# A change to a kernel

A Trainium2 kernel in raw Bass. Each change is traced through the code before it is run; then its result is given, and at the end why.

## The inputs

From the reference program:

~~~python
kernel_name = 'mk_vit_tower_d1_tok_img256_r4_ca8fe8'
~~~

The reference program's inputs, by name, type and shape:

~~~text
x: float32 [16, 1, 224, 224]
L0_tok_W: float32 [64, 64]
L0_tok_b: float32 [64]
L0_attn_Wk: float32 [64, 64]
L0_attn_Wq: float32 [64, 64]
L0_attn_Wv: float32 [64, 64]
L0_attn_Wlr: float32 [64, 1]
L0_attn_blr: float32 [1]
L0_attn_Ws: float32 [2, 64, 64]
L0_attn_bs: float32 [2, 64]
L0_ffn_ln1_w: float32 [64]
L0_ffn_ln2_w: float32 [64]
L0_ffn_wq: float32 [64, 64]
L0_ffn_wk: float32 [32, 64]
L0_ffn_wv: float32 [32, 64]
L0_ffn_wo: float32 [64, 64]
L0_ffn_router_w: float32 [8, 64]
L0_ffn_w1: float32 [8, 170, 64]
L0_ffn_w2: float32 [8, 64, 170]
L0_ffn_w3: float32 [8, 170, 64]
~~~

## The kernel

This version passes the check below. Parts that the changes do not touch are left out, as marked.

~~~python
from contextlib import ExitStack
import numpy as np
import concourse.bass as bass
from concourse import mybir
F32 = mybir.dt.float32
F32R = mybir.dt.float32r
BF16 = mybir.dt.bfloat16
ALU = mybir.AluOpType
ACT = mybir.ActivationFunctionType
AX = mybir.AxisListType
IMAGES = 16
SIDE = 28
TOK = SIDE * SIDE
TP = 112
NT = TOK // TP
D = 64
PATCH = 8
NH, NKV, HD = 4, 2, 16
QK = (NH + NKV) * HD
# ... lines 20 to 30 left out
Q_ROWS = 96
# ... lines 32 to 37 left out
C_FOLD = C_DEN + 128
C_LOW64 = C_FOLD + 64
C_LOW32 = C_LOW64 + 1
C_MAXROW = C_LOW32 + 1
C_RANK = C_MAXROW + NH
C_HALF = C_RANK + NT * NE
C_ALL = C_HALF + NT
def shape_constants():
# ... lines 46 to 48 left out
    for out in range(3):
        for r in range(128):
            part, d = (r % 64) // 16, r % 16
            src = (out * 2 + r // 64) * HD + d
# ... lines 53 to 59 left out
    for r in range(128):
        c[32 * (r // 32) + HD, C_DEN + r // 32] = 1
    c[:, C_FOLD:C_FOLD + 64] = np.concatenate([np.eye(64), np.eye(64)])
    c[64:, C_LOW64] = -1
    c[32:64, C_LOW32] = -1
    for h in range(NH):
# ... lines 66 to 68 left out
    inv = 1.0 / 10000.0 ** (np.arange(0, HD, 2, dtype=np.float32) / HD)
    freqs = np.outer(np.arange(TOK, dtype=np.float32), inv)
    emb = np.concatenate([freqs, freqs], -1)
    sign = np.where(np.arange(HD) < HD // 2, -1, 1).astype(np.float32)
    cos = np.tile(np.cos(emb).T, (NH + NKV, 1))
    sin = np.tile((np.sin(emb) * sign).T, (NH + NKV, 1))
# ... lines 75 to 80 left out
        self.bank = bank
class Steps:
    def __init__(self, eng, sem):
        self.eng, self.sem, self.start, self.n, self.base = eng, sem, 0, 0, 0
    def round(self, i, per):
        self.n, self.base = 0, self.start + i * per
    def link(self, ins):
        self.n += 1
        ins.then_inc(self.sem, 1)
        self.eng.wait_ge(self.sem, self.base + self.n)
def vit_block(nc, A):
    ctx = ExitStack()
    with ctx:
# ... lines 94 to 98 left out
        rope = sb("rope", [QK, 2, TOK])
        sel = sb("sel", [128, 6, 128], F32R)
# ... lines 101 to 112 left out
        NA = 2 * QK + NKV * HD
# ... lines 114 to 124 left out
        wo = sb("wo", [128, D])
        hx_store = nc.dram_tensor("hx_store", (TP, IMAGES, 2 * NT * D), F32, kind="Internal").ap()
        gacc = sb("gacc", [D + 1, 2, D])
        gtmp = sb("gtmp", [D + 1, 2, D])
        pv = sb("pv", [128, TOK])
        patch = pv[0:D + 1, :]
# ... lines 131 to 144 left out
        h2_held, x2_held = sb("h2_held", [TP, NT, D]), sb("x2_held", [TP, NT, D])
        rest = sb("rest", [TP, NT, D])
        sq2 = sb("sq2", [TP, NT, D])
        st2 = sb("st2", [TP, 8, NT])
        xd2 = sb("xd2", [TP, NT, 2, D])
        xd = sb("xd", [TP, NT, 2, D])
        xh = sb("xh", [128, TOK], F32R)
        xs = sb("xs", [128, TOK], F32R)
        xm = sb("xm", [128, TOK], F32R)
        xmh = sb("xmh", [128, TOK], F32R)
        qk = sb("qk", [QK, TOK])
        qkh = sb("qkh", [QK, TOK], F32R)
        qkl = sb("qkl", [QK, TOK], F32R)
        qx = sb("qx", [Q_ROWS, NH, TOK], F32R)
        kx = sb("kx", [Q_ROWS, NKV, TOK], F32R)
        v1 = sb("v1", [TP, NT, NKV, 32])
        mx = sb("mx", [TP, NT, 32])
        pt = sb("pt", [128, 2, NH, TOK])
        mraw = pt[:].rearrange("p a h n -> p (a h n)")[:, 0:2 * PAIRS * PAIR_W]
        rden = sb("rden", [TP, NT, NH])
        ke2 = sb("ke2", [TP, NT, D + 2])
        yn = sb("yn", [128, TOK])
        qk_sin = yn[0:QK, :]
        rt = sb("rt", [TP, 8, NT, NE])
        wt = sb("wt", [TP, NT, 40])
        wth = xmh[0:40, :]
# ... lines 171 to 181 left out
        for s in range(2):
            hid = [hh[0:TP, k // 3, k % 3, :].rearrange("p (t f) -> p t f", f=D) for k in range(6)]
            IM.append(Image(
                patch=(patch, yn[0:D + 1, :])[s], hx_row=(hx_row, hx_b)[s],
                h=(h_in, hx_b[:, 0:NT * D].rearrange("p (t f) -> p t f", f=D))[s],
                x1=(x1, hx_b[:, NT * D:].rearrange("p (t f) -> p t f", f=D))[s],
                xt=(xt[:], cols(xd))[s], at=(at[:], cols(xd2))[s],
# ... lines 189 to 191 left out
                dz=(dz[:], rows(su, 1))[s], dz1=(dz1[:], rows(bw, 0))[s], st=(st, st2)[s], bank=4 * s))
        P = ctx.enter_context(nc.psum_tensor("P", [128, 8, BANK], F32))
        flat = P[:, :, :].rearrange("p b n -> p (b n)")
        def tiles(b):
            return P[0:TP, b, 0:NT * D].rearrange("p (t f) -> p t f", f=D)
        def tok_cols(c):
            t0, t1 = CHUNKS[c]
            return slice(t0 * TP, t1 * TP)
# ... lines 200 to 206 stand in the diff
            order, stages = stages[0], list(stages[1:])
            for which in order:
                next(stages[which], None)
# ... lines 210 to 244 stand in the diff
            sig1 keys_saved alr_ready si1_ready slope1_ready a1_ready values_read z2_ps sig2 si2_ready
            slope2_ready dz2_ready da_ps dz1_ready grad_ps dve_steps grads_summed pool_steps""".split()
        S1 = [{n: sem(f"{n}_{s}") for n in in_first} for s in range(2)]
        def first_pass(eng, image):
# ... lines 249 to 255 stand in the diff
                             (wk_t[:], A["wk_t"]), (wq_t[:], A["wq_t"]), (w1l_t[:], A["w1l_t"]), (ws[:], A["ws"]),
                             (wproj[:, 64:193], A["wproj"]), (wqproj[:, D:], A["wqp"]),
                             (araw[0:64, :], A["attnw"]), (araw[64:128, :], A["attnw"]),
# ... lines 259 to 261 left out
                             (w2[:], A["w2"]), (wo[:], A["wo"])):
                sp.dma_start(dst, src).then_inc(S["loaded"], 16)
            with sp.Fori(0, IMAGES // 2) as r:
# ... lines 265 to 272 left out
            for s in range(2):
                sp.wait_ge(S1[s]["hx_stored"], 16 * (IMAGES // 2) + 16)
# ... lines 275 to 279 left out
            def result_out(i):
                sp.wait_ge(S["out_ready"], i + 2)
# ... lines 282 to 284 left out
            with sp.Fori(0, IMAGES - 3) as i:
                result_out(i)
                hx_in(i + 3)
            for i in range(IMAGES - 3, IMAGES):
                result_out(i)
            sp.wait_ge(S["out_sent"], 16 * IMAGES + 16)
        N_LOADS = 19
        @block.gpsimd
        def _(pool):
            setting = Steps(pool, S["pool_set"])
            settings = [(v1[:], 0.0), (mx[:], 0.0), (wt[:], 0.0), (gacc[:], 0.0),
                        (kx[64:96, :, :].bitcast(F32), 1.0), (wproj[:, 193:194], 0.0),
                        (v1[:, :, :, HD:HD + 1], 1.0)]
# ... lines 298 to 305 left out
            def image(r, s):
# ... lines 307 to 310 left out
                for layer, (given, out, done) in enumerate((("si1_ready", m.sp1, "slope1_ready"),
# ... lines 312 to 314 left out
                    nc.gpsimd.tensor_tensor(out, m.si, m.sg, ALU.mult).then_inc(S["pool_steps"], 1)
                    nc.gpsimd.tensor_tensor(m.sq, m.si, m.sg, ALU.add).then_inc(S["pool_steps"], 1)
# ... lines 317 to 324 left out
            def memory(i):
# ... lines 326 to 330 left out
            def prepare(i):
                pool.wait_ge(S["xd_ps"], 2 * i + 1)
                pool.sem_inc(S["waited"], 1)
                nc.gpsimd.memset(qx[64:96, :, :].bitcast(F32), 0.0).then_inc(S["qx_zero"], 1)
                pool.wait_ge(S["qx_zero"], i + 1)
                yield
            def maxima(i):
                yield
            def scores(i):
                for n, (kb, q0, q1) in enumerate(PIECES):
                    if q0 == kb * TP:
                        for hp in range(2):
                            pool.wait_ge(S["exp_done"], i * 22 + 2 * n + hp + 1)
                            pool.sem_inc(S["waited"], 1)
                            d = pt[0:TP, kb % 2, 2 * hp:2 * hp + 2, kb * TP:(kb + 1) * TP]
                            nc.gpsimd.affine_select(out=d, in_=d, compare_op=ALU.is_ge, fill=0.0, base=0,
                                                    pattern=[[0, 2], [1, TP]], channel_multiplier=-1
# ... lines 348 to 361 stand in the diff
                        if p == 0:
                            pool.sem_inc(S["waited"], 1)
                            ins = nc.gpsimd.tensor_copy(zacc[:, cols], zz[:, g % 2, 0:w])
                        else:
                            ins = nc.gpsimd.tensor_tensor(zacc[:, cols], zacc[:, cols], zz[:, g % 2, 0:w], ALU.add)
                        ins.then_inc(S["z_added"], 1)
                        pool.wait_ge(S["z_added"], 8 * j + g + 1)
                    yield
            second_pass(pool, memory, prepare, maxima, scores, after, experts)
        @block.tensor
        def _(pe):
            mm = nc.tensor.matmul
            def transposes(src, rows, b, ready):
                pe.sem_inc(S["waited"], 1)
                for c, (t0, t1) in enumerate(CHUNKS):
                    for t in range(t0, t1):
                        last = nc.tensor.transpose(P[0:rows, b + c, (t - t0) * TP:(t - t0 + 1) * TP],
                                                   src(t), ident[0:TP, 0:TP])
                    last.then_inc(ready, 1)
            pe.wait_ge(S["loaded"], 16 * N_LOADS)
            pe.wait_ge(S["set_done"], 1)
            mm(P[0:D, 0, 0:D], wk_t[:], ws[0:D, 0, :], start=True, stop=True).then_inc(S["wz0_ps"], 1)
            pe.wait_ge(S["wproj_ready"], 1)
            def tiled(b, lhs, rhs, ready):
                for t in range(NT):
                    last = mm(P[0:TP, b, t * D:(t + 1) * D], lhs(t), rhs, start=True, stop=True)
                last.then_inc(ready, 1)
            def image(r, s):
# ... lines 390 to 394 left out
                tiled(b, lambda t: m.patch[:, tile(t)], tokw[:], S["h_ps"])
# ... lines 396 to 400 left out
                for t in range(NT):
                    o = b * BANK + t * 256
                    last = mm(flat[0:TP, o:o + 194], m.xt[:, tile(t)], wproj[:], start=True, stop=True)
# ... lines 404 to 409 left out
                tiled(b + 2, lambda t: m.at[:, tile(t)], ws[:, 1, :], S["z2_ps"])
# ... lines 411 to 413 left out
                for t in range(NT):
                    mm(P[0:D + 1, b + 3, 256 + D:256 + 2 * D], m.a1[:, t, 0:D + 1], m.dz[:, t, :],
# ... lines 416 to 418 left out
                tiled(b + 2, lambda t: m.xt[0:D, tile(t)], w1l_t[:], S["da_ps"])
# ... lines 420 to 422 left out
                for t in range(NT):
                    last = mm(P[0:D + 1, b + 3, 256:256 + D], m.ke[:, t, 0:D + 1], m.dz1[:, t, :],
# ... lines 425 to 429 left out
            mm(P[0:D, 0, 0:D], wq_t[:], nws[0:D, 0, :], start=True, stop=True).then_inc(S["wz_ps"], 1)
# ... lines 431 to 433 left out
            def turned(src):
                return lambda t: src[:, t, :, :].rearrange("p a f -> p (a f)")
            def memory(i):
# ... lines 437 to 440 left out
                for t in range(NT):
                    last = mm(flat[0:TP, 4 * BANK + t * 128:4 * BANK + t * 128 + 128], xt[:, t * TP:(t + 1) * TP],
# ... lines 443 to 449 left out
                tiled(4, lambda t: at[:, t * TP:(t + 1) * TP], nws[:, 1, :], S["pre_ps"])
                yield
                pe.wait_ge(S["z2_used"], i + 1)
                yield
            def prepare(i):
                pe.wait_ge(S["xd_ready"], i + 1)
                transposes(turned(xd), 128, 0, S["xd_ps"])
# ... lines 457 to 490 stand in the diff
                    for h in range(NH):
                        n = qt * NH + h
                        o = (n % 2) * BANK if qt < 4 else 0
                        if n >= 2:
                            pe.wait_ge(S["smax_read"], 28 * i + n - (1 if qt < 4 else 0))
                        keys = (qt + 1) * TP
                        for k0 in range(0, keys, BANK):
                            k1 = min(keys, k0 + BANK)
                            diag = max(k0, qt * TP)
                            mm(flat[0:TP, o + k0:o + k1], qx[:, h, qt * TP:keys], kx[:, h // 2, k0:k1],
                               start=True, stop=diag >= k1)
                            if diag < k1:
# ... lines 503 to 509 stand in the diff
                    for t in range(t0, t1):
                        last = mm(P[64:96, c, (t - t0) * TP:(t - t0 + 1) * TP], mx[:, t, :], ident[0:TP, 0:TP],
                                  start=True, stop=True)
# ... lines 513 to 515 left out
                def weights(n):
                    kb, q0, q1 = PIECES[n]
                    for hp in range(2):
# ... lines 519 to 521 left out
                        for j in range(2):
                            last = mm(P[0:TP, (m % 2) * 2 + j, 0:q1 - q0], kx[:, hp, kb * TP:(kb + 1) * TP],
                                      qx[:, 2 * hp + j, q0:q1], start=True, stop=True)
                        last.then_inc(S["st_ps"], 1)
                def values(n):
# ... lines 527 to 530 left out
                    c = q0 >= 448
                    for h in range(NH):
                        last = mm(P[32 * h:32 * h + 32, 6 + c, q0 - 448 * c:q1 - 448 * c], v1[:, kb, h // 2, :],
                                  pt[0:TP, kb % 2, h, q0:q1], start=(kb == 0), stop=(kb == (6 if c else 3)))
                    last.then_inc(S["pv_ps"], 1)
                weights(0)
                pe.wait_ge(S["out_ready"], i + 1)
                yield
                for n in range(1, len(PIECES) + 1):
                    if n < len(PIECES):
                        weights(n)
                    values(n - 1)
                    yield
# ... lines 544 to 564 stand in the diff
                    c, p, k = n // 12, n // 3 % 4, n % 3
                    m = TAIL_W if k == 2 else MAIN
                    for b, ready, freed in ((2, "h1_ps", "silu_done"), (4, "h3_ps", "hh_ready")):
# ... lines 568 to 570 left out
                        for w in (wmh, wml):
                            last = mm(P[0:m, b + n % 2, 0:width(c)], w[:, o:o + m], xm[:, tok_cols(c)],
                                      start=(w is wmh), stop=(w is wml))
                        last.then_inc(S[ready], 1)
                def down(g):
                    c, p = g // 4, g % 4
                    w = width(c)
                    if g >= 1:
                        pe.wait_ge(S["bw_saved"], 8 * j + g)
                    mm(P[:, 7, 0:w], selp[:, p, :], wts[:, tok_cols(c)], start=True,
# ... lines 581 to 584 left out
                    for e in range(2):
                        mm(P[64 * e:64 * e + 64, 6, 0:w], w2[:, 3 * p + e, :], hh[:, g % 2, e, 0:w], start=True,
                           stop=False)
                    for e in range(2):
# ... lines 589 to 608 stand in the diff
                pe.wait_ge(S["z_added"], 8 * j + 8)
                for t in range(NT):
                    last = mm(P[0:TP, 6, t * D:(t + 1) * D], zacc[:, t * TP:(t + 1) * TP],
# ... lines 612 to 614 left out
            second_pass(pe, memory, prepare, maxima, scores, after, experts)
        @block.scalar
        def _(act):
            copy = lambda out, in_: nc.scalar.activation(out, in_, ACT.Copy)
            def evacuate(dst, rows, b, ps, ready, i, per, n):
                for c in range(2):
                    act.wait_ge(S[ps], i * per + n + c)
                    copy(dst[0:rows, tok_cols(c)], P[0:rows, b + c, 0:width(c)]).then_inc(S[ready], 1)
            act.wait_ge(S["set_done"], 1)
            def image(r, s):
                m, S = IM[s], S1[s]
                b = m.bank
                def evacuate(dst, n):
                    for c in range(2):
                        act.wait_ge(S["xt_ps"], 6 * r + n + c)
                        copy(dst[0:D, tok_cols(c)], P[0:D, b + c, 0:width(c)]).then_inc(S["xt_ready"], 1)
                act.wait_ge(S["h_ps"], r + 1)
                act.wait_ge(S["hx_stored"], 16 * r + 16)
                copy(m.h, tiles(b)).then_inc(S["h_saved"], 1)
                yield
                evacuate(m.xt, 1)
# ... lines 636 to 642 left out
                evacuate(m.at, 3)
# ... lines 644 to 646 left out
                nc.scalar.activation(m.sg, tiles(b + 2), ACT.Sigmoid).then_inc(S["sig2"], 1)
                yield
                evacuate(m.xt, 5)
                yield
            first_pass(act, image)
            def memory(i):
                evacuate(xt, D, 4, "pre_ps", "ar_ready", i, 6, 1)
# ... lines 654 to 656 left out
                nc.scalar.activation(sg[:], zq[:, :, 0:D], ACT.Tanh, scale=0.5).then_inc(S["tanh_z"], 1)
                yield
                evacuate(at, D, 4, "pre_ps", "ar_ready", i, 6, 4)
                yield
                act.wait_ge(S["pre_ps"], 6 * i + 6)
                nc.scalar.activation(sg[:], tiles(4), ACT.Tanh, scale=0.5).then_inc(S["tanh_z2"], 1)
                yield
# ... lines 664 to 682 stand in the diff
                act.wait_ge(S["mxt_ps"], 2 * i + 1)
                for h in range(NH):
                    nc.scalar.activation(qx[64:96, h, tok_cols(0)], P[64:96, 0, 0:width(0)], ACT.Copy,
                                         scale=con[64:96, C_MAXROW + h:C_MAXROW + h + 1]
                                         ).then_inc(S["mrow_act"], 1)
                for n, (kb, q0, q1) in enumerate(PIECES):
                    if kb >= 2:
                        act.wait_ge(S["pv_ps"], 11 * i + first_piece(kb - 1))
                    for hp in range(2):
                        m = 2 * n + hp
                        act.wait_ge(S["st_ps"], 22 * i + m + 1)
                        b = (m % 2) * 2
                        nc.scalar.activation(pt[0:TP, kb % 2, 2 * hp:2 * hp + 2, q0:q1],
# ... lines 696 to 714 stand in the diff
                        act.wait_ge(S["h1_ps"], 24 * j + n + 1)
                        if n >= 2:
# ... lines 717 to 725 stand in the diff
                        if g >= 2:
                            act.wait_ge(S["z_ready"], 8 * j + g - 1)
                        copy(bw[:, g % 2, 0:w], P[:, 7, 0:w]).then_inc(S["bw_saved"], 1)
                    yield
            second_pass(act, memory, prepare, maxima, scores, after, experts)
        @block.vector
        def _(dve):
# ... lines 733 to 737 left out
            def mean_rstd(src, centre, var, rstd, n, link, st=st, sq=sq[:], xc=xc[:]):
                if centre:
                    link(V.reduce_sum(st[:, 0, :], src, axis=AX.X))
                    link(V.tensor_scalar(st[:, 1, :], st[:, 0, :], 1.0 / D, None, ALU.mult))
                    link(V.tensor_tensor(xc, src, over_tiles(st[:, 1, :]), ALU.subtract))
                    src = xc
                link(V.tensor_tensor(sq, src, src, ALU.mult))
                link(V.reduce_sum(st[:, 5, :], sq, axis=AX.X))
                V.tensor_scalar(st[:, 2, :], st[:, 5, :], 1.0 / D, EPS_LN if centre else EPS_RMS, ALU.mult,
                                ALU.add).then_inc(var, 1)
# ... lines 748 to 750 left out
            V.tensor_copy(sel[:], con[:, C_SELH:C_SELH + 768].rearrange("p (o r) -> p o r", o=6))
# ... lines 752 to 754 left out
            for raw, hi, lo, ln in ((araw, wah, wal, 0), (rraw, wrh, wrl, 1), (mraw, wmh, wml, 1)):
                link(V.tensor_scalar(raw[:], raw[:], lnw[:, ln:ln + 1], None, ALU.mult))
# ... lines 757 to 767 left out
            dve.sem_inc(S["out_ready"], 1)
            chains = [Steps(dve, S1[s]["dve_steps"]) for s in range(2)]
            def image(r, s):
                m, S = IM[s], S1[s]
                chains[s].round(r, D1)
# ... lines 773 to 776 left out
                V.tensor_tensor(m.x1, m.xc, over_tiles(m.st[:, 3, :]), ALU.mult).then_inc(S["x1_ready"], 1)
# ... lines 778 to 781 left out
                V.tensor_tensor(m.si, pr[:, :, 0:D], m.sg, ALU.mult).then_inc(S["si1_ready"], 1)
                dve.wait_ge(S["si1_ready"], r + 1)
                V.tensor_tensor(m.a1[:, :, 0:D], m.ke[:, :, 0:D], m.si, ALU.add).then_inc(S["a1_ready"], 1)
# ... lines 785 to 787 left out
                link(V.tensor_scalar(m.st[:, 6, :], m.st[:, 4, :], MAX_ALR * 2.0 / D, None, ALU.mult))
# ... lines 789 to 791 left out
                V.tensor_tensor(m.si, tiles(b + 2), m.sg, ALU.mult).then_inc(S["si2_ready"], 1)
                dve.wait_ge(S["si2_ready"], r + 1)
                link(V.tensor_tensor(m.xc, m.xc, m.si, ALU.add))
                link(V.tensor_tensor(m.dp, m.xc, over_tiles(m.st[:, 6, :]), ALU.mult))
                dve.wait_ge(S["slope2_ready"], r + 1)
                V.tensor_tensor(m.dz, m.dp, m.sp2, ALU.mult).then_inc(S["dz2_ready"], 1)
# ... lines 798 to 800 left out
                link(V.tensor_tensor(m.xc, tiles(b + 2), m.dp, ALU.add))
                V.tensor_tensor(m.dz1, m.xc, m.sp1, ALU.mult).then_inc(S["dz1_ready"], 1)
                yield
                dve.wait_ge(S["grad_ps"], r + 1)
                V.tensor_tensor(gacc[:], gacc[:], P[0:D + 1, b + 3, 256:256 + 2 * D].rearrange(
                    "p (l n) -> p l n", l=2), ALU.add).then_inc(S["grads_summed"], 1)
                dve.wait_ge(S["grads_summed"], r + 2)
                assert chains[s].n == D1, chains[s].n
                yield
            first_pass(dve, image)
            link(V.tensor_scalar(gtmp[:], gacc[:], -1.0, None, ALU.mult))
            link(V.tensor_tensor(gtmp[:], gacc[:], gtmp[:], ALU.max))
            link(V.tensor_scalar(gtmp[:], gtmp[:], EPS_ADAM, None, ALU.add))
            link(V.reciprocal(gtmp[:], gtmp[:]))
            link(V.tensor_tensor(gtmp[:], gacc[:], gtmp[:], ALU.mult))
            link(V.tensor_scalar(gtmp[:], gtmp[:], LR, None, ALU.mult))
            link(V.tensor_scalar(nws[:], ws[:], 1.0 - LR * WD, None, ALU.mult))
# ... lines 818 to 823 left out
            def normed(src, i, link, stats, squares, var, rstd, count, dup, ready):
                mean_rstd(src, False, S[var], S[rstd], count, link, stats, squares)
                V.tensor_tensor(dup[:], src.unsqueeze(2).broadcast_to([TP, NT, 2, D]),
                                stats[:, 3, :].unsqueeze(2).unsqueeze(3).broadcast_to([TP, NT, 2, D]),
                                ALU.mult).then_inc(S[ready], 1)
            def low_parts(dst, high, low, b, given, ready, i):
                r = dst.shape[0]
                for c in range(2):
                    dve.wait_ge(S[given], 2 * i + c + 1)
                    V.scalar_tensor_tensor(dst[:, tok_cols(c)], high[:, tok_cols(c)].bitcast(F32),
                                           con[0:r, low:low + 1], P[0:r, b + c, 0:width(c)], ALU.mult,
                                           ALU.add).then_inc(S[ready], 1)
            pre = Steps(dve, S["pre_steps"])
            post = Steps(dve, S["post_steps"])
            route = Steps(dve, S["route_steps"])
            def memory(i):
                pre.round(i, D_MEMORY)
                yield
                zq = flat[0:TP, 4 * BANK:4 * BANK + NT * 128].rearrange("p (t f) -> p t f", f=128)
                dve.wait_ge(S["tanh_z"], i + 1)
                pre.link(V.scalar_tensor_tensor(sq[:], sg[:], 1.0, zq[:, :, 0:D], ALU.add, ALU.mult))
                V.scalar_tensor_tensor(a1[:, :, 0:D], sq[:], 0.5, zq[:, :, D:], ALU.mult,
                                       ALU.add).then_inc(S["a1_used"], 1)
                dve.wait_ge(S["a1_used"], i + 1)
                pre.link(V.tensor_tensor(h2[:], a1[:, :, 0:D], h_in, ALU.add))
# ... lines 849 to 851 left out
                dve.wait_ge(S["tanh_z2"], i + 1)
                V.scalar_tensor_tensor(sq[:], sg[:], 1.0, tiles(4), ALU.add, ALU.mult).then_inc(S["z2_used"], 1)
                dve.wait_ge(S["z2_used"], i + 1)
                pre.link(V.scalar_tensor_tensor(h2[:], sq[:], 0.5, h2[:], ALU.mult, ALU.add))
                yield
                mean_rstd(h2[:], True, S["var_pre"], S["rstd_pre"], 2 * i + 1, pre.link)
                pre.link(V.tensor_tensor(x2[:], xc[:], over_tiles(st[:, 3, :]), ALU.mult))
                normed(x2[:], i, pre.link, st, sq[:], "var_pre", "rstd_pre", 2 * i + 2, xd, "xd_ready")
                assert pre.n == D_MEMORY, pre.n
                yield
            def prepare(i):
                low_parts(xs, xh, C_LOW64, 0, "xh_ready", "xs_ready", i)
# ... lines 864 to 883 stand in the diff
                        n = qt * NH + h
                        dve.wait_ge(S["smax_ps"], 28 * i + n + 1)
# ... lines 886 to 892 stand in the diff
                dve.wait_ge(S["held"], i + 1)
                dve.wait_ge(S["mxt_ps"], 2 * i + 2)
                for h in range(NH):
                    V.tensor_scalar(qx[64:96, h, tok_cols(1)], P[64:96, 1, 0:width(1)],
                                    con[64:96, C_MAXROW + h:C_MAXROW + h + 1], None,
                                    ALU.mult).then_inc(S["mrow_dve"], 1)
                yield
            rank = con[0:TP, C_RANK:C_RANK + NT * NE].rearrange("p (t e) -> p t e", e=NE)
            def after(i):
# ... lines 902 to 924 stand in the diff
                dve.wait_ge(S["logit_ps"], i + 1)
                lg = P[0:TP, 7, 0:NT * NE].rearrange("p (t e) -> p t e", e=NE)
                link(V.reduce_max(st2[:, 0, :], lg, axis=AX.X))
                V.tensor_tensor(rs(0), lg, over_tiles(st2[:, 0, :], NE), ALU.subtract).then_inc(S["logit_read"], 1)
                yield
                dve.wait_ge(S["exp_r"], i + 1)
# ... lines 931 to 936 stand in the diff
                    link(V.tensor_tensor(rs(3), src, over_tiles(st2[:, 4 + k, :], NE), ALU.is_equal))
                    link(V.tensor_tensor(rs(3), rs(3), rank, ALU.mult))
                    link(V.reduce_max(st2[:, 6, :], rs(3), axis=AX.X))
                    link(V.tensor_tensor(rs(4 + k), rank, over_tiles(st2[:, 6, :], NE), ALU.is_equal))
                    if k == 0:
                        link(V.scalar_tensor_tensor(rs(2), rs(4), -2.0, rs(1), ALU.mult, ALU.add))
                        src = rs(2)
                    yield
                link(V.tensor_tensor(rs(5), rs(5), rs(4), ALU.add))
                link(V.tensor_tensor(rs(1), rs(1), rs(5), ALU.mult))
                link(V.reduce_sum(st2[:, 6, :], rs(1), axis=AX.X))
                link(V.tensor_scalar(st2[:, 6, :], st2[:, 6, :], EPS_TOP, None, ALU.add))
                link(V.reciprocal(st2[:, 6, :], st2[:, 6, :]))
                link(V.tensor_tensor(wt[:, :, 0:NE], rs(1), over_tiles(st2[:, 6, :], NE), ALU.mult))
                V.tensor_copy(wt[:, :, 32:40], wt[:, :, 0:NE]).then_inc(S["wt_ready"], 1)
                yield
                low_parts(wts, wth, C_LOW32, 6, "wth_ready", "wts_ready", i)
# ... lines 954 to 962 stand in the diff
                        g = n // 3
                        dve.wait_ge(S["silu_done"], 24 * j + n + 1)
                        dve.wait_ge(S["h3_ps"], 24 * j + n + 1)
                        if g >= 2:
                            dve.wait_ge(S["y_ps"], 8 * j + g - 1)
# ... lines 968 to 975 stand in the diff
                        if g >= 2:
                            dve.wait_ge(S["z_added"], 8 * j + g - 1)
                        V.tensor_tensor(zz[:, g % 2, 0:w], bw[:, g % 2, 0:w], P[:, 6, 0:w],
                                        ALU.mult).then_inc(S["z_ready"], 1)
                    yield
                dve.wait_ge(S["fold_ps"], j + 1)
# ... lines 982 to 988 stand in the diff
    return next(n for n, p in enumerate(PIECES) if p[0] == kb)
def lay_out(x, L0_tok_W, L0_tok_b, L0_attn_Wk, L0_attn_Wq, L0_attn_Wv, L0_attn_Wlr, L0_attn_blr, L0_attn_Ws,
# ... lines 991 to 993 left out
    patches = x.reshape(IMAGES, n, PATCH, n, PATCH).transpose(2, 4, 0, 1, 3).reshape(D, IMAGES * TOK)
# ... lines 995 to 999 left out
    half = HD // 2
    swap = (np.arange(QK) // HD) * HD + (np.arange(QK) % HD + half) % HD
# ... lines 1002 to 1015 left out
    wo = zero(128, D)
    for h in range(NH):
        wo[32 * h:32 * h + HD] = L0_ffn_wo[:, h * HD:(h + 1) * HD].T
    con, rope = shape_constants()
    out = {
        "con": con, "rope": rope, "patches": patches,
# ... lines 1022 to 1026 left out
        "w13": w13, "w2": w2, "wo": wo,
    }
    return {k: np.ascontiguousarray(v) for k, v in out.items()}
def kernel(**inputs):
# ... lines 1031 to 1035 left out
    out = nc.dram_tensor("out_tokens", (IMAGES * TOK, D), F32, kind="ExternalOutput").ap()
# ... lines 1037 to 1039 left out
    return r.results[0]["out_tokens"].reshape(IMAGES, TOK, D)
~~~

## The check

Each version is built for the chip and then run in the instruction-level simulator with its race detector on. The run must end, and the outputs must be finite and agree with the reference within bounds. A version can fail by a data race, a semaphore race, a deadlock, NaN or inf, wrong values, a read of memory that it has not written, or a refusal by the build. The simulator fills memory that was never written with NaN and refuses most reads of bytes that still belong to an earlier tile.

## Change 1, to the kernel above

~~~diff
--- before.py
+++ after.py
@@ -200,7 +200,7 @@
         def width(c):
             return (CHUNKS[c][1] - CHUNKS[c][0]) * TP
         def spread_rows(copy, o, c):
-            dst, first, b = kx if o == 2 else qx, 0 if o == 2 else 2 * o, (2 * o + c) % 4
+            dst, first, b = kx if o == 2 else qx, 0 if o == 2 else 2 * o, c
             copy(dst[0:64, first, tok_cols(c)], P[0:64, b, 0:width(c)])
             return copy(dst[0:64, first + 1, tok_cols(c)], P[64:128, b, 0:width(c)])
         def in_turn(*stages):
@@ -210,35 +210,34 @@
             for stage in stages:
                 for _ in stage:
                     pass
-        def second_pass(eng, memory, prepare, maxima, scores, after, experts):
-            experts_and_maxima = [0, 1] * 28
-            scores_and_memory = [0, 0, 1] * 6
-            after_and_prepare = [0, 1] * 4
+        def second_pass(eng, memory, prepare, maxima, scores, after, experts, sum_up=lambda i: None):
+            scores_and_memory = [0, 1, 0, 1, 0, 0, 1, 0, 0, 1, 0, 1]
+            experts_and_rest = [0, 1, 0, 1, 0, 2, 0, 1, 0, 2, 0, 1, 2, 0, 2, 0, 1, 2, 0, 2, 0, 2] + [0, 3] * 20
             def round_(i, first=False, last=False):
                 if first:
                     in_turn([], memory(i))
                     in_turn([], prepare(i))
                     in_turn([], maxima(i))
-                else:
-                    in_turn(experts_and_maxima, experts(i - 1), maxima(i))
+                before = iter(()) if first else experts(i - 1)
                 if last:
                     in_turn([], scores(i))
-                    in_turn([], after(i))
-                    in_turn([], experts(i))
+                    in_turn(experts_and_rest, before, after(i), iter(()), iter(()))
                 else:
                     in_turn(scores_and_memory, scores(i), memory(i + 1))
-                    in_turn(after_and_prepare, after(i), prepare(i + 1))
+                    in_turn(experts_and_rest, before, after(i), prepare(i + 1), maxima(i + 1))
+                sum_up(i)
             round_(0, first=True)
             with eng.Fori(1, IMAGES - 1) as i:
                 round_(i)
             round_(IMAGES - 1, last=True)
+            in_turn([], experts(IMAGES - 1))
         names = """loaded set_done weights_split wz0_ps wproj_ready dve_steps
             nws_ready wz_ps wqproj_ready hx_back hx_free pre_ps ar_ready a1_used
             xd_ready xd_ps xh_ready xs_ready qk_ps v_saved rope_done qkh_ready qkl_ready spread_ps qx_zero
             smax_ps smax_read mxt_ps mrow_act mrow_dve st_ps exp_done diag_done pv_ps pv_saved den_ps
             yn_ready rden_ready rdent_ps wo_ps logit_ps logit_read exp_r wt_ready wt_ps wth_ready wts_ready bw_ps
             bw_saved h1_ps h3_ps hh_ready y_ps z_ready z_added fold_ps out_ready out_sent
-            pool_set waited tanh_z tanh_z2 rope_read rows_act rows_dve held post_steps pre_steps route_steps z2_used rest_ready
+            pool_set waited tanh_z tanh_z2 rope_read rows_act rows_dve held post_steps pre_steps route_steps z2_used wo_used rest_ready
             rstd_post rstd_pre silu_done var_post var_pre xd2_ps xd2_ready xm_ready xmh_ready""".split()
         S = {n: sem(n) for n in names}
         in_first = """patch_in patch_used h_ps h_saved var_ready rstd_ready x1_ready hx_stored xt_ps xt_ready proj_ps
@@ -249,7 +248,7 @@
             with eng.Fori(0, IMAGES // 2) as r:
                 in_turn([0, 1] * 9, image(r, 0), image(r, 1))
         block = ctx.enter_context(nc.Block())
-        D1, D_MEMORY, D_AFTER, D_ROUTER = 9, 11, 4, 21
+        D1, D_MEMORY, D_AFTER, D_ROUTER = 9, 11, 3, 21
         @block.sync
         def _(sp):
             for dst, src in ((con[:], A["con"]), (rope[:], A["rope"]), (tokw[:], A["tokw"]),
@@ -348,14 +347,16 @@
                                                     ).then_inc(S["diag_done"], 1)
                     yield
             def after(i):
-                yield
-                yield
+                for k in range(3):
+                    yield
                 rstd(st2, "var_post", "rstd_post", i + 1)
                 yield
             def experts(j):
-                for n in range(27):
-                    if n % 3 == 2 and n > 2:
-                        g = n // 3 - 1
+                yield
+                yield
+                for n in range(28):
+                    if n % 3 == 0 and n > 3:
+                        g = n // 3 - 2
                         c, p = g // PAIRS, g % PAIRS
                         w, cols = width(c), tok_cols(c)
                         pool.wait_ge(S["z_ready"], 8 * j + g + 1)
@@ -457,34 +458,33 @@
                 yield
                 pe.wait_ge(S["xs_ready"], 2 * i + 2)
                 for c in range(2):
+                    if c == 1:
+                        pe.wait_ge(S["rope_read"], 2 * i + 1)
                     for k in range(2):
                         for w in (wah, wal):
-                            last = mm(P[0:QK, 2 - 2 * c + k, 0:width(c)], w[:, k * QK:(k + 1) * QK],
+                            last = mm(P[0:QK, k, 0:width(c)], w[:, k * QK:(k + 1) * QK],
                                       xs[:, tok_cols(c)], start=(w is wah), stop=(w is wal))
                     last.then_inc(S["qk_ps"], 1)
-                pe.wait_ge(S["rope_read"], 2 * i + 1)
+                    yield
+                pe.wait_ge(S["rope_read"], 2 * i + 2)
                 for t in range(NT):
                     for w in (wah, wal):
-                        last = mm(P[0:TP, 2, t * 32:(t + 1) * 32], xs[:, t * TP:(t + 1) * TP], w[:, 2 * QK:],
+                        last = mm(P[0:TP, 0, t * 32:(t + 1) * 32], xs[:, t * TP:(t + 1) * TP], w[:, 2 * QK:],
                                   start=(w is wah), stop=(w is wal))
                 last.then_inc(S["qk_ps"], 1)
                 yield
-                yield
                 pe.wait_ge(S["qkl_ready"], i + 1)
+                pe.wait_ge(S["v_saved"], i + 1)
                 for o in range(3):
                     for c in range(2):
-                        n = 2 * o + c
-                        if o == 2:
-                            pe.wait_ge(S["rows_act" if c == 0 else "rows_dve"], 3 * i + 1)
-                        if n == 2:
-                            pe.wait_ge(S["v_saved"], i + 1)
-                        b = n % 4
-                        mm(P[:, b, 0:width(c)], sel[0:QK, o, :], qkh[:, tok_cols(c)], start=True, stop=False)
-                        mm(P[:, b, 0:width(c)], sel[0:QK, 3 + o, :], qkl[:, tok_cols(c)], start=False,
+                        if o:
+                            pe.wait_ge(S["rows_act" if c == 0 else "rows_dve"], 3 * i + o)
+                        mm(P[:, c, 0:width(c)], sel[0:QK, o, :], qkh[:, tok_cols(c)], start=True, stop=False)
+                        mm(P[:, c, 0:width(c)], sel[0:QK, 3 + o, :], qkl[:, tok_cols(c)], start=False,
                            stop=True).then_inc(S["spread_ps"], 1)
+                    yield
                 pe.wait_ge(S["rows_act"], 3 * i + 3)
                 pe.wait_ge(S["rows_dve"], 3 * i + 3)
-                yield
             def maxima(i):
                 pe.wait_ge(S["qx_zero"], i + 1)
                 for qt in range(NT):
@@ -503,7 +503,8 @@
                                 last = mm(flat[0:TP, o + diag:o + k1], idb[:],
                                           maskb[:, diag - qt * TP:k1 - qt * TP], start=False, stop=True)
                         last.then_inc(S["smax_ps"], 1)
-                        yield
+                        if qt >= 4 or h % 2:
+                            yield
             def scores(i):
                 pe.wait_ge(S["smax_read"], 28 * i + 28)
                 for c, (t0, t1) in enumerate(CHUNKS):
@@ -544,21 +545,17 @@
             def after(i):
                 pe.wait_ge(S["pv_saved"], 2 * i + 2)
                 for t in range(NT):
-                    last = mm(P[0:TP, 4, t * NH:(t + 1) * NH], pv[:, t * TP:(t + 1) * TP],
+                    last = mm(P[0:TP, 0, t * NH:(t + 1) * NH], pv[:, t * TP:(t + 1) * TP],
                               con[:, C_DEN:C_DEN + NH], start=True, stop=True)
                 last.then_inc(S["den_ps"], 1)
+                yield
                 pe.wait_ge(S["rden_ready"], i + 1)
-                transposes(turned(xd2), 128, 4, S["rdent_ps"])
+                transposes(turned(xd2), 128, 0, S["rdent_ps"])
                 yield
                 pe.wait_ge(S["yn_ready"], 2 * i + 2)
-                for t in range(NT):
-                    last = mm(P[0:TP, 6, t * D:(t + 1) * D], yn[:, t * TP:(t + 1) * TP], wo[:], start=True,
-                              stop=True)
-                last.then_inc(S["wo_ps"], 1)
-                yield
-                yield
-                pe.wait_ge(S["xd2_ready"], i + 1)
-                transposes(turned(xd2), 128, 4, S["xd2_ps"])
+                tiled(0, lambda t: yn[:, t * TP:(t + 1) * TP], wo[:], S["wo_ps"])
+                yield
+                pe.wait_ge(S["wo_used"], i + 1)
                 yield
             def experts(j):
                 def up(n):
@@ -589,20 +586,24 @@
                         last = mm(P[64 * e:64 * e + 64, 6, 0:w], w2[64 * e:64 * e + TAIL, 3 * p + 2, :],
                                   hh[64 * e:64 * e + TAIL, g % 2, 2, 0:w], start=False, stop=True)
                     last.then_inc(S["y_ps"], 1)
+                pe.wait_ge(S["xd2_ready"], j + 1)
+                transposes(turned(xd2), 128, 4, S["xd2_ps"])
+                yield
                 pe.wait_ge(S["xm_ready"], 2 * j + 2)
                 for t in range(NT):
                     for w in (wrh, wrl):
                         last = mm(P[0:TP, 7, t * NE:(t + 1) * NE], xm[:, t * TP:(t + 1) * TP], w[:],
                                   start=(w is wrh), stop=(w is wrl))
                 last.then_inc(S["logit_ps"], 1)
-                for n in range(26):
+                yield
+                for n in range(27):
                     if n < 24:
                         up(n)
-                    if n == 3:
+                    if n == 4:
                         pe.wait_ge(S["wt_ready"], j + 1)
                         transposes(lambda t: wt[:, t, :], 40, 6, S["wt_ps"])
-                    if n % 3 == 1 and n > 1:
-                        if n == 4:
+                    if n % 3 == 2 and n > 2:
+                        if n == 5:
                             pe.wait_ge(S["wts_ready"], 2 * j + 2)
                         down(n // 3 - 1)
                     yield
@@ -664,19 +665,20 @@
             def prepare(i):
                 evacuate(xh, 128, 0, "xd_ps", "xh_ready", i, 2, 1)
                 yield
+                yield
+                yield
                 act.wait_ge(S["qk_ps"], 3 * i + 3)
-                v = P[0:TP, 2, 0:NT * 32].rearrange("p (t g d) -> p t g d", g=NKV, d=HD)
+                v = P[0:TP, 0, 0:NT * 32].rearrange("p (t g d) -> p t g d", g=NKV, d=HD)
                 for g in range(NKV):
                     last = copy(v1[:, :, g, 0:HD], v[:, :, g, :])
                 last.then_inc(S["v_saved"], 1)
-                yield
                 act.wait_ge(S["rope_done"], i + 1)
                 copy(qkh[:], qk[:]).then_inc(S["qkh_ready"], 1)
                 yield
                 for o in range(3):
                     act.wait_ge(S["spread_ps"], 6 * i + 2 * o + 1)
                     spread_rows(copy, o, 0).then_inc(S["rows_act"], 1)
-                yield
+                    yield
             def maxima(i):
                 yield
             def scores(i):
@@ -696,19 +698,18 @@
                                              P[0:TP, b:b + 2, 0:q1 - q0], ACT.Exp,
                                              scale=float(HD) ** -0.5).then_inc(S["exp_done"], 1)
                     yield
-            def after(i):
                 act.wait_ge(S["pv_ps"], 11 * i + 11)
                 for c in range(2):
                     copy(pv[:, tok_cols(c)], P[:, 6 + c, 0:width(c)]).then_inc(S["pv_saved"], 1)
-                yield
-                yield
-                yield
-                evacuate(xmh, 128, 4, "xd2_ps", "xmh_ready", i, 2, 1)
+            def after(i):
                 yield
             def experts(j):
+                evacuate(xmh, 128, 4, "xd2_ps", "xmh_ready", j, 2, 1)
+                yield
                 act.wait_ge(S["logit_read"], j + 1)
                 nc.scalar.activation(rt[:, 1, :, :], rt[:, 0, :, :], ACT.Exp).then_inc(S["exp_r"], 1)
-                for n in range(26):
+                yield
+                for n in range(27):
                     if n < 24:
                         w = width(n // 12)
                         r = TAIL_W if n % 3 == 2 else MAIN
@@ -717,9 +718,9 @@
                             act.wait_ge(S["hh_ready"], 24 * j + n - 1)
                         nc.scalar.activation(su[0:r, n % 2, 0:w], P[0:r, 2 + n % 2, 0:w],
                                              ACT.Silu).then_inc(S["silu_done"], 1)
-                    if n == 3:
+                    if n == 4:
                         evacuate(wth, 40, 6, "wt_ps", "wth_ready", j, 2, 1)
-                    if n % 3 == 1 and n > 1:
+                    if n % 3 == 2 and n > 2:
                         g = n // 3 - 1
                         w = width(g // 4)
                         act.wait_ge(S["bw_ps"], 8 * j + g + 1)
@@ -864,20 +865,19 @@
                 yield
                 for c in range(2):
                     dve.wait_ge(S["qk_ps"], 3 * i + c + 1)
-                    b = 2 - 2 * c
-                    V.tensor_tensor(qk[:, tok_cols(c)], P[0:QK, b, 0:width(c)], rope[:, 0, tok_cols(c)], ALU.mult)
-                    V.tensor_tensor(qk_sin[:, tok_cols(c)], P[0:QK, b + 1, 0:width(c)], rope[:, 1, tok_cols(c)],
+                    V.tensor_tensor(qk[:, tok_cols(c)], P[0:QK, 0, 0:width(c)], rope[:, 0, tok_cols(c)], ALU.mult)
+                    V.tensor_tensor(qk_sin[:, tok_cols(c)], P[0:QK, 1, 0:width(c)], rope[:, 1, tok_cols(c)],
                                     ALU.mult).then_inc(S["rope_read"], 1)
+                    yield
                 dve.wait_ge(S["rope_read"], 2 * i + 2)
                 V.tensor_tensor(qk[:], qk[:], qk_sin[:], ALU.add).then_inc(S["rope_done"], 1)
-                yield
                 dve.wait_ge(S["qkh_ready"], i + 1)
                 V.tensor_tensor(qkl[:], qk[:], qkh[:].bitcast(F32), ALU.subtract).then_inc(S["qkl_ready"], 1)
                 yield
                 for o in range(3):
                     dve.wait_ge(S["spread_ps"], 6 * i + 2 * o + 2)
                     spread_rows(V.tensor_copy, o, 1).then_inc(S["rows_dve"], 1)
-                yield
+                    yield
             def maxima(i):
                 for qt in range(NT):
                     for h in range(NH):
@@ -886,7 +886,8 @@
                         o = (n % 2) * BANK if qt < 4 else 0
                         V.reduce_max(mx[:, qt, h:h + 1], flat[0:TP, o:o + (qt + 1) * TP],
                                      axis=AX.X).then_inc(S["smax_read"], 1)
-                        yield
+                        if qt >= 4 or h % 2:
+                            yield
             def scores(i):
                 V.tensor_copy(h2_held[:], h2[:])
                 V.tensor_copy(x2_held[:], x2[:]).then_inc(S["held"], 1)
@@ -902,23 +903,25 @@
                 post.round(i, D_AFTER)
                 link = post.link
                 dve.wait_ge(S["den_ps"], i + 1)
-                link(V.reciprocal(rden[:], P[0:TP, 4, 0:NT * NH].rearrange("p (t h) -> p t h", h=NH)))
+                link(V.reciprocal(rden[:], P[0:TP, 0, 0:NT * NH].rearrange("p (t h) -> p t h", h=NH)))
                 V.tensor_copy(xd2[:].rearrange("p t a (b n) -> p t (a b) n", n=32),
                               rden[:].unsqueeze(3).broadcast_to([TP, NT, NH, 32])).then_inc(S["rden_ready"], 1)
+                yield
                 for c in range(2):
                     dve.wait_ge(S["rdent_ps"], 2 * i + c + 1)
-                    V.tensor_tensor(yn[:, tok_cols(c)], pv[:, tok_cols(c)], P[:, 4 + c, 0:width(c)],
+                    V.tensor_tensor(yn[:, tok_cols(c)], pv[:, tok_cols(c)], P[:, c, 0:width(c)],
                                     ALU.mult).then_inc(S["yn_ready"], 1)
                 yield
                 dve.wait_ge(S["wo_ps"], i + 1)
-                link(V.tensor_tensor(x2_held[:], x2_held[:], tiles(6), ALU.add))
+                V.tensor_tensor(x2_held[:], x2_held[:], tiles(0), ALU.add).then_inc(S["wo_used"], 1)
+                dve.wait_ge(S["wo_used"], i + 1)
+                yield
+                normed(x2_held[:], i, link, st2, sq2[:], "var_post", "rstd_post", i + 1, xd2, "xd2_ready")
+                assert post.n == D_AFTER, post.n
+                yield
+            def sum_up(i):
                 V.tensor_tensor(rest[:], h2_held[:], x2_held[:], ALU.add).then_inc(S["rest_ready"], 1)
-                yield
-                normed(x2_held[:], i, link, st2, sq2[:], "var_post", "rstd_post", i + 1, xd2, "xd2_ready")
-                yield
-                low_parts(xm, xmh, C_LOW64, 4, "xmh_ready", "xm_ready", i)
-                yield
-                assert post.n == D_AFTER, post.n
+                dve.wait_ge(S["rest_ready"], i + 1)
             def router(i):
                 route.round(i, D_ROUTER)
                 link = route.link
@@ -931,6 +934,7 @@
                 link(V.reduce_sum(st2[:, 1, :], rs(1), axis=AX.X))
                 link(V.reciprocal(st2[:, 1, :], st2[:, 1, :]))
                 link(V.tensor_tensor(rs(1), rs(1), over_tiles(st2[:, 1, :], NE), ALU.mult))
+                yield
                 src = rs(1)
                 for k in range(2):
                     link(V.reduce_max(st2[:, 4 + k, :], src, axis=AX.X))
@@ -954,9 +958,12 @@
                 assert route.n == D_ROUTER, route.n
                 yield
             def experts(j):
+                low_parts(xm, xmh, C_LOW64, 4, "xmh_ready", "xm_ready", j)
+                yield
                 routing = router(j)
                 next(routing)
-                for n in range(27):
+                yield
+                for n in range(28):
                     if n < 24:
                         w = width(n // 12)
                         r = TAIL_W if n % 3 == 2 else MAIN
@@ -968,8 +975,8 @@
                         V.tensor_tensor(hh[0:r, g % 2, n % 3, 0:w], su[0:r, n % 2, 0:w],
                                         P[0:r, 4 + n % 2, 0:w], ALU.mult).then_inc(S["hh_ready"], 1)
                     next(routing, None)
-                    if n % 3 == 2 and n > 2:
-                        g = n // 3 - 1
+                    if n % 3 == 0 and n > 3:
+                        g = n // 3 - 2
                         w = width(g // 4)
                         dve.wait_ge(S["y_ps"], 8 * j + g + 1)
                         dve.wait_ge(S["bw_saved"], 8 * j + g + 1)
@@ -982,7 +989,7 @@
                 dve.wait_ge(S["out_sent"], j * 16 + 16)
                 V.tensor_tensor(res[:], rest[:], tiles(6), ALU.add).then_inc(S["out_ready"], 1)
                 yield
-            second_pass(dve, memory, prepare, maxima, scores, after, experts)
+            second_pass(dve, memory, prepare, maxima, scores, after, experts, sum_up)
 PIECES = [(kb, q0, q1) for kb in range(NT)
           for q0, q1 in (((kb * TP, 448), (448, TOK)) if kb < 4 else ((kb * TP, TOK),))]
 def first_piece(kb):
~~~

### Trace

**Step 1. Hunks in order.**
- `spread_rows`: PSUM bank becomes `c` (0 or 1).
- `second_pass`: `scores(i)` and `memory(i+1)` now come first. Then `experts(i-1)`, `after(i)`, `prepare(i+1)` and `maxima(i+1)` are interleaved by `experts_and_rest`. `sum_up` and semaphore `wo_used` are new.
- `D_AFTER` goes from 4 to 3.
- Pool: yields shift in `after`, and `experts` uses group `n // 3 - 2`.
- PE `prepare`: qk, v and spreads all move to banks 0 and 1, with new waits.
- PE and DVE `maxima`: fewer yields.
- PE `after`: banks 4 to 6 become 0 and 1. The xd2 transposes for the router move into `experts`.
- PE `experts`: two leading stages, and indices shift by one.
- ACT: v moves to bank 0, the pv copies move into `scores`, and the xmh evacuation moves into `experts`.
- DVE: rope, den, yn and wo read banks 0 and 1. `low_parts(xm…)` moves into `experts`, and `rest` into `sum_up`.

**Step 2. `D_AFTER` and link counts.** `post` links once for `reciprocal`. `normed` uses `mean_rstd(src, False, …)`, which links for the square and the sum. That is 3, matching `D_AFTER`. The dropped link on `x2_held` is replaced by `then_inc(S["wo_used"], 1)` and `dve.wait_ge(S["wo_used"], i + 1)`, so the later read of `x2_held` is ordered.

**Step 3. `prepare` alone, in the prologue (i = 0).** PE writes qk for c=0 into banks 0 and 1. It then waits `rope_read >= 1` before c=1 and `rope_read >= 2` before v. DVE increments `rope_read` once per c, after reading both banks. ACT reads v from bank 0 after `qk_ps >= 3`. PE waits `v_saved` before spreading. For o=1, bank 0 waits `rows_act >= 1` and bank 1 waits `rows_dve >= 1`. For o=2 both need 2, and the end needs 3. Each reuse is closed by its own wait when `prepare` runs by itself.

**Step 4. The interleave.** `experts_and_rest` begins `[0, 1, 0, 1, 0, 2, 0, 1, 0, 2, 0, 1, 2, …]`. With E, A and P for experts, after and prepare, the order is E1 A1 E2 A2 E3 P1 E4 A3 E5 P2 E6 A4 P3. In round 0 `before` is `iter(())`, so PE issues A1 A2 P1 A3 P2 A4 P3.

PE stages in round 0:
- A1: `den` into bank 0, then `den_ps`.
- A2: waits `rden_ready >= 1`, then `transposes(turned(xd2), 128, 0, S["rdent_ps"])` into banks 0 and 1.
- P1 (i = 1): waits `xd_ready >= 2`, then `transposes(turned(xd), 128, 0, S["xd_ps"])` into banks 0 and 1.
- A3: waits `yn_ready >= 2`, then wo into bank 0.
- P2: waits `xs_ready >= 4`, then qk for c=0 into banks 0 and 1.
- A4: waits `wo_used >= 1`.

**Step 5. Does anything hold P1 until the A2 result has been read?** The reader is DVE A2: `dve.wait_ge(S["rdent_ps"], 2 * i + c + 1)`, then `V.tensor_tensor(yn…, P[:, c, 0:width(c)], …)`. It signals `yn_ready`, but PE first waits for that in A3, after P1. P1's only wait is `xd_ready >= 2`. DVE produced that in `memory(1)`, which precedes `after(0)` on DVE and so precedes the yn reads. `rden_ready` in A2 also precedes them.

PE therefore runs the xd transposes into bank 0 straight behind the rdent transposes, while DVE is released by `rdent_ps` to read bank 0. No semaphore orders the DVE read against the second PE write. The Trainium skill's PSUM page says the hardware neither arbitrates nor stalls when two engines meet in one bank and quadrant, and that this raises a collision. Here the bytes are the same as well. The old code had these in separate banks: rdent in 4 and 5, xd in 0 and 1.

**Step 6. Is A3 behind P1's readers?** ACT `evacuate(xh, 128, 0, "xd_ps", …)` reads banks 0 and 1, and DVE `low_parts(xs, xh, C_LOW64, 0, …)` reads them again after `xh_ready`. PE A3 waits only for `yn_ready`, which DVE signals in A2, ahead of its own P1. So wo may overwrite bank 0 before xh or xs are read. P2 repeats the pattern: it waits only `xs_ready`, while DVE's wo read lies in DVE A3 and `wo_used` is awaited at PE A4, one stage too late. Three unordered pairs exist in round 0.

**Step 7. Could experts hide this in later rounds?** In round 1, E3 is `up(0)`. Its waiting lines are left out. Round 0 has no experts at all, so the pair in step 5 stands without them.

**Step 8. Round order and `out_ready`.** PE `scores(i)` still has `weights(0)` and then `pe.wait_ge(S["out_ready"], i + 1)`. DVE begins with `dve.sem_inc(S["out_ready"], 1)`, and `experts(j)` ends with one increment. The SP wait `i + 2` for result i agrees with that count.

Previously `experts(i-1)` ran before `scores(i)`, giving i + 1. Now it runs after. In round 0 the wait is 1 and passes. In round 1 the wait is 2, but only 1 is present. The increment for j=0 needs `fold_ps` from PE `experts(0)`, which stands behind this wait on PE's queue. PE never goes on: a certain hang in round 1.

**Step 9. Is round 0 reached and run as far as `after(0)`?** `scores(0)` passes with `out_ready` 1. ACT's pv copies follow `pv_ps >= 11` in the last part of its `scores`, after its exps. PE A1 waits `pv_saved >= 2`, which those copies give. The `memory(1)` stages keep the same stage order on every engine. No printed line blocks before A2.

**Step 10. Remaining places.** `yn` shares bytes with `qk_sin`. The rope writes of P2 come after DVE A3's wait on `wo_ps`, so the PE reads of `yn` are finished. Moving `low_parts(xm…)` into `experts` keeps xmh and banks 4 and 5 behind `xmh_ready`. `sum_up` writes `rest` after DVE `experts(i-1)` has read it into `res`, on the same queue and with later waits between.

**Step 11. Weighing.** Two faults are certain on the printed lines. The unordered PE write and DVE read of banks 0 and 1 occurs in round 0, at `after(0)` with `prepare(1)`. The hang on `out_ready` occurs in round 1, at `scores(1)`, which is later in time. The forecast is that the race detector stops the run first, on PSUM bank 0 or 1. The hang ranks second.

Verdict before the run: it fails with a data race (chance of passing: 2 in 100).

### Result

The version failed with a data race.

~~~text
PsumBankConflict: PSUM bank conflict (core 0): DVE READ(P) and the earlier PE WRITE(P) both use PSUM bank 0, partitions 0-31, and nothing orders them: the earlier instruction is PE instruction #1292 and engine DVE is only synchronized with PE instructions through #1285.
Prior Instruction I-1104 :  PE Matmult out=[dt.float32@P_set+336:[[4096, 128], [1, 112]]] in=[dt.float32@con_set:[[1781, 112], [1, 112]], dt.float32@xd_set+384:[[896, 112], [1, 128]]] start_tensor_calc=True stop_tensor_calc=True is_transpose=True tile_size=(128, 128) tile_position=(0, 0)  update:S[xd_ps]++1
Current Instruction I-3884 : DVE TensorTensor wait:S[rdent_ps]>=1 out=[dt.float32@yn_set:[[784, 128], [1, 448]]] in=[dt.float32@pv_set:[[784, 128], [1, 448]], dt.float32@P_set:[[4096, 128], [1, 448]]] op=AluOpType.mult  update:S[yn_ready]++1
~~~

## Trying a fix

Step 5 found this: DVE's `yn` product, waiting `rdent_ps`, reads bank 0 while PE #1292, an `xd` transpose signalling `xd_ps`, is ordered only through #1285. Steps 6 and 8 hold too; `maxima` also starts before `prepare`'s trailing row waits, its eighth stage against seven slots.

~~~diff
--- before.py
+++ after.py
@@ -456,6 +456,6 @@
                 pe.wait_ge(S["xd_ready"], i + 1)
                 transposes(turned(xd), 128, 0, S["xd_ps"])
-                yield
                 pe.wait_ge(S["xs_ready"], 2 * i + 2)
+                yield
                 for c in range(2):
                     if c == 1:
@@ -484,7 +484,7 @@
                            stop=True).then_inc(S["spread_ps"], 1)
                     yield
+            def maxima(i):
                 pe.wait_ge(S["rows_act"], 3 * i + 3)
                 pe.wait_ge(S["rows_dve"], 3 * i + 3)
-            def maxima(i):
                 pe.wait_ge(S["qx_zero"], i + 1)
                 for qt in range(NT):
@@ -536,5 +536,5 @@
                     last.then_inc(S["pv_ps"], 1)
                 weights(0)
-                pe.wait_ge(S["out_ready"], i + 1)
+                pe.wait_ge(S["out_ready"], i)
                 yield
                 for n in range(1, len(PIECES) + 1):
@@ -552,9 +552,9 @@
                 pe.wait_ge(S["rden_ready"], i + 1)
                 transposes(turned(xd2), 128, 0, S["rdent_ps"])
-                yield
                 pe.wait_ge(S["yn_ready"], 2 * i + 2)
+                yield
                 tiled(0, lambda t: yn[:, t * TP:(t + 1) * TP], wo[:], S["wo_ps"])
-                yield
                 pe.wait_ge(S["wo_used"], i + 1)
+                yield
                 yield
             def experts(j):
~~~

Each PE stage now waits for its readers before yielding banks 0 and 1, and `maxima` waits for the spread rows itself. Every awaited DVE or ACT stage needs only PE work already issued. `out_ready` holds 1 at round 1 and i afterwards, so waiting for i passes and still covers the older fold. The remaining risks are a wait for 0 in round 0 and left-out aliases between the experts' buffers and those of `prepare`. Chance of passing: 72 in 100.

The patched version failed with a data race.

~~~text
RaceCondition: Single-core race (core 0)
WRITE(rest) without proper synchronization with prior op READ(rest) which is DVE instruction #578, but this WRITE is only synchronized with DVE instructions through #576.
Prior Instruction I-4542 : DVE TensorTensor wait:S[out_sent]>=R[DVE_tmp_4539] out=[dt.float32@dz_set:[[448, 112], [1, 448]]] in=[dt.float32@rest_set:[[448, 112], [1, 448]], dt.float32@P_set+3072:[[4096, 112], [1, 448]]] op=AluOpType.add  update:S[out_ready]++1
Current Instruction I-4543 : DVE TensorTensor out=[dt.float32@rest_set:[[448, 112], [1, 448]]] in=[dt.float32@h2_held_set:[[448, 112], [1, 448]], dt.float32@x2_held_set:[[448, 112], [1, 448]]] op=AluOpType.add  update:S[rest_ready]++1
~~~

### A second try, on top of the first

The run shows the first fault gone and one that it hid: no bank conflict is named now, but `rest`. DVE #578, I-4542, is the `res` sum of `experts`, reading `rest` and raising `out_ready`; I-4543 is the write of `rest` in `sum_up`, synchronized only through #576. Change 1 moved that write from `after`, where links lay between the two, to right behind the flush of `experts(i - 1)`, where `experts` is the stage that ends last. Step 10 had assumed waits between them. The write needs a wait on the reader's own increment. `out_ready` starts at 1 and gains one per `experts` call, so it is i + 1 at `sum_up(i)`, in round 0 too. The following write of `h2_held` is already behind the `rest_ready` wait.

~~~diff
--- before.py
+++ after.py
@@ -921,4 +921,5 @@
                 yield
             def sum_up(i):
+                dve.wait_ge(S["out_ready"], i + 1)
                 V.tensor_tensor(rest[:], h2_held[:], x2_held[:], ALU.add).then_inc(S["rest_ready"], 1)
                 dve.wait_ge(S["rest_ready"], i + 1)
~~~

The wait counts the increment that I-4542 itself raises, so the write of `rest` follows its read. It cannot hang: DVE has issued every increment it counts, the initial one and those of `experts` through i - 1. DVE alone raises `out_ready`, and later increments follow on its own queue. The other same-engine reuses recounted have waits between them. A further race on a left-out alias, or in a later round, remains possible. Chance of passing: 80 in 100.

The patched version passed the check.

The last run confirms the `rest` wait and that all the edits together pass; it proves no hunk alone, nor anything on a chip, where it was not run. The patch cures the faults. It gives up some overlap: "before yielding" holds expert stages on other banks behind `yn_ready`, `xs_ready` and `wo_used`. "Each PE stage now waits for its readers" is false: the readers of `den`, of qk for both c, of v and of the spread rows are waited for only where the banks are next written, in a later PE stage.

## Why change 1 failed

The rule that decides the bank fault is the checker's, from the message, and the Trainium skill's PSUM page states it too: two engines in one bank and quadrant must be ordered. Before the change the rdent result sat in banks 4 and 5 and needed no wait against the xd transposes.

A chip could be harmed by the bank fault: that page reports a collision error and wrong reads, and the bytes here are also overwritten.

The second fault's rule is also the checker's: between two DVE compute instructions, a write needs synchronization with the earlier read of the same bytes, even on one engine's queue.

The trace in hindsight. The forecast was right by the right cause; step 5 decided it.

Step 10 is false: "with later waits between". The order list holds 30 expert entries and DVE's `experts` has 31 yields, so the `res` add runs in the final flush and `sum_up` followed with no wait. The first try kept that gap and its run showed the race.

The trace missed a further place: PE's row waits after `prepare`'s seventh yield ran in the flush, after `maxima` had started; the patched version has them in `maxima`.

Step 6's other pairs and step 8's hang (wait 2, one increment present) recount correctly. Neither was seen in a run, since the first try mended them together with step 5's pair. Step 7 left `up(0)`'s unseen waits undecided.

To carry over. When stages that had separate PSUM banks are interleaved on shared ones, write out the writing engine's issue order and check that each write waits for the previous occupant's last reader, including waits placed after a generator's final yield. Do the same for a buffer whose reader and writer the new order brings together on one engine.
